# Raw Bass kernel for the conditioned-attention residual block: hand-written semaphores, float32r hi/lo split matmuls, eight chunks of 512 rows

A Trainium2 kernel in raw Bass, reviewed for correctness before it was run.

## The reference

~~~python
import numpy as np
import jax
import jax.numpy as jnp
def _softmax(x, axis=-1):
    return jax.nn.softmax(x, axis=axis)
def _gelu(x):
    return jax.nn.gelu(x, approximate=True)
def _silu(x):
    return jax.nn.silu(x)
def _sigmoid(x):
    return jax.nn.sigmoid(x)
def _layernorm(x, axis=-1, eps=1e-05):
    m = jnp.mean(x, axis=axis, keepdims=True)
    v = jnp.var(x, axis=axis, keepdims=True)
    return (x - m) / jnp.sqrt(v + eps)
def _scatter_add(tgt, idx, src, axis=0):
    return tgt.at[idx].add(src)
def _segment_sum(src, seg, n):
    return jax.ops.segment_sum(src, seg, n)
kernel_name = 'mk_cond_resid_d1_seqx_r2_7f8ea8'
def setup_inputs(seed: int=0):
    np.random.seed(seed)
    _w = jnp.asarray
    def _rec_inputs():
        import jax
        import jax.numpy as jnp
        _rk = jax.random.key(seed)
        x = -5.722e-05 + 0.9998 * jax.random.normal(jax.random.fold_in(_rk, 1), (2, 2048, 512), jnp.float32)
        _lenS = 2048 - jax.random.randint(jax.random.fold_in(_rk, 7), (2,), 0, max(1, 2048 // 4) + 1, jnp.int32)
        _lenS2 = 2048 - jax.random.randint(jax.random.fold_in(_rk, 8), (2,), 0, max(1, 2048 // 4) + 1, jnp.int32)
        cond_1024 = -0.0142567 + 1.00875 * jax.random.normal(jax.random.fold_in(_rk, 11), (2, 512), jnp.float32)
        return (x, cond_1024)
    x, cond_1024 = _rec_inputs()
    def _L0_cond_setup():
        import jax, jax.numpy as jnp
        import numpy as np
        MODEL_DIM = 512
        NUM_HEADS = 16
        HEAD_DIM = MODEL_DIM // NUM_HEADS
        BATCH = 16
        KEY_LEN = 2048
        key = jax.random.key(seed)
        ks = jax.random.split(key, 10)
        u = lambda k, shape: jax.random.uniform(k, shape, jnp.float32, -0.5, 0.5)
        return {'hidden_states': jax.random.normal(ks[0], (BATCH, 1, MODEL_DIM), jnp.float32), 'key_value_states': jax.random.normal(ks[1], (BATCH, KEY_LEN, MODEL_DIM), jnp.float32), 'Wq': u(ks[2], (MODEL_DIM, MODEL_DIM)), 'bq': u(ks[3], (MODEL_DIM,)), 'Wk': u(ks[4], (MODEL_DIM, MODEL_DIM)), 'bk': u(ks[5], (MODEL_DIM,)), 'Wv': u(ks[6], (MODEL_DIM, MODEL_DIM)), 'bv': u(ks[7], (MODEL_DIM,)), 'Wo': u(ks[8], (MODEL_DIM, MODEL_DIM)), 'bo': u(ks[9], (MODEL_DIM,))}
    _L0_cond_all = _L0_cond_setup()
    _L0_cond_in = {k: v for k, v in _L0_cond_all.items() if k in ('Wq', 'bq', 'Wk', 'bk', 'Wv', 'bv', 'Wo', 'bo')}
    del _L0_cond_all
    return {'x': x, 'cond_1024': cond_1024, 'L0_cond_Wq': _L0_cond_in['Wq'], 'L0_cond_bq': _L0_cond_in['bq'], 'L0_cond_Wk': _L0_cond_in['Wk'], 'L0_cond_bk': _L0_cond_in['bk'], 'L0_cond_Wv': _L0_cond_in['Wv'], 'L0_cond_bv': _L0_cond_in['bv'], 'L0_cond_Wo': _L0_cond_in['Wo'], 'L0_cond_bo': _L0_cond_in['bo']}
def reference(x, cond_1024, L0_cond_Wq, L0_cond_bq, L0_cond_Wk, L0_cond_bk, L0_cond_Wv, L0_cond_bv, L0_cond_Wo, L0_cond_bo):
    import jax
    import jax.numpy as jnp
    def _L0_cond_ref(hidden_states, key_value_states, Wq, bq, Wk, bk, Wv, bv, Wo, bo):
        import jax, jax.numpy as jnp
        import numpy as np
        MODEL_DIM = 512
        NUM_HEADS = 16
        HEAD_DIM = MODEL_DIM // NUM_HEADS
        BATCH = 16
        KEY_LEN = 2048
        B, K = (key_value_states.shape[0], key_value_states.shape[1])
        H, Dh = (NUM_HEADS, HEAD_DIM)
        q = hidden_states @ Wq.T + bq
        k = key_value_states @ Wk.T + bk
        v = key_value_states @ Wv.T + bv
        q = q.reshape(B, 1, H, Dh).transpose(0, 2, 1, 3)
        k = k.reshape(B, K, H, Dh).transpose(0, 2, 1, 3)
        v = v.reshape(B, K, H, Dh).transpose(0, 2, 1, 3)
        q = q / jnp.sqrt(jnp.asarray(Dh, q.dtype))
        scores = jnp.einsum('bhqd,bhkd->bhqk', q, k)[:, :, 0, :]
        attn = jnp.clip(scores, 0.0, 1.0)
        context = attn[..., None] * v
        context = context.transpose(0, 2, 1, 3).reshape(B, K, H * Dh)
        output = context @ Wo.T + bo
        return output
    x = x + _L0_cond_ref(cond_1024[:, None, :], x, L0_cond_Wq, L0_cond_bq, L0_cond_Wk, L0_cond_bk, L0_cond_Wv, L0_cond_bv, L0_cond_Wo, L0_cond_bo)
    return x
_drawn_inputs = setup_inputs
def setup_inputs(seed=0):
    import zlib
    import numpy as np
    out = dict(_drawn_inputs(seed))
    spreads = {}
    factors = {'L0_cond_bo': 5.945}
    for name, (base, spread) in spreads.items():
        noise = np.random.default_rng([zlib.crc32(name.encode()), seed]).standard_normal(out[name].shape)
        drawn = base * np.exp(spread * noise) if base else spread * noise
        out[name] = jnp.asarray(drawn.astype(out[name].dtype))
    for name, factor in factors.items():
        out[name] = (out[name] * factor).astype(out[name].dtype)
    return out
~~~

## The kernel

A first version; none has passed the check yet.

The kernel folds the single query into the key weights, so that scores become one small matmul per chunk, and it never materialises K. The value, score and output products run as float32r matmuls on hi and lo parts, to keep near-fp32 accuracy at the faster matmul rate. All of x stays in SBUF: chunks 4 to 7 first stage the raw weights, and each chunk is updated in place and stored. Chunk 0 is prepared tile by tile with the work shared over ScalarE, GpSimd and VectorE, after which a pipelined loop handles two chunks per trip.

~~~python
from contextlib import ExitStack
import numpy as np
import concourse.bass as bass
from concourse import mybir
P = 128
BATCH = 2
LEN = 2048
D = 512
HEADS = 16
HEAD_DIM = D // HEADS
KT = D // P
MT = D // P
NT = D // P
ROWS = 512
PER_BATCH = LEN // ROWS
CHUNKS = BATCH * PER_BATCH
REP = P // HEADS
CHUNK = KT * ROWS
SCALE = float(HEAD_DIM) ** -0.5
ROW_HI, ROW_LO, ROW_SMALL = 0, HEADS, 2 * HEADS
C_SELECT = 0
C_SAME = C_SELECT + P
C_HEAD = C_SAME + P
C_LO = C_HEAD + HEADS
C_ALL = C_LO + 1
F32 = mybir.dt.float32
F32R = mybir.dt.float32r
ALU = mybir.AluOpType
ACT = mybir.ActivationFunctionType
def build(nc, x_t, wv_t, wo_t, wq_t, wk_t, cond_t, columns, constants, out_t):
    with ExitStack() as ctx:
        def sb(name, shape, dtype=F32):
            return ctx.enter_context(nc.sbuf_tensor(name, shape, dtype))
        def sem(name):
            return ctx.enter_context(nc.semaphore(name))
        x_all = sb("x_all", [P, CHUNKS * CHUNK])
        def staged(chunk):
            return x_all[:, chunk * CHUNK:(chunk + 1) * CHUNK].rearrange("p (t n) -> p t n", t=KT)
        wv_raw, wo_raw, wk_raw, wq_raw = (staged(c) for c in (4, 5, 6, 7))
        x_hi = sb("x_hi", [P, BATCH, KT, ROWS], F32R)
        x_lo = sb("x_lo", [P, BATCH, KT, ROWS], F32R)
        wv_hi = sb("wv_hi", [P, KT, D], F32R)
        wv_lo = sb("wv_lo", [P, KT, D], F32R)
        wo_hi = sb("wo_hi", [P, MT, D], F32R)
        wo_lo = sb("wo_lo", [P, MT, D], F32R)
        a_for_hi = sb("a_for_hi", [P, BATCH, KT, P], F32R)
        a_for_lo = sb("a_for_lo", [P, BATCH, KT, P], F32R)
        select = sb("select", [P, P], F32R)
        score_hi = sb("score_hi", [P, ROWS], F32R)
        score_parts = sb("score_parts", [P, ROWS], F32R)
        relu = sb("relu", [P, ROWS])
        attn = sb("attn", [P, ROWS])
        context = sb("context", [P, MT, ROWS])
        ctx_hi = sb("ctx_hi", [P, BATCH, MT, ROWS], F32R)
        ctx_lo = sb("ctx_lo", [P, BATCH, MT, ROWS], F32R)
        cond = sb("cond", [P, KT, BATCH])
        cols = sb("cols", [P, 4, MT])
        const = sb("const", [P, C_ALL])
        q_sum = sb("q_sum", [P, MT, BATCH])
        q_heads = sb("q_heads", [P, MT, BATCH, HEADS])
        bk_q = sb("bk_q", [P, MT, BATCH])
        c_score = sb("c_score", [P, BATCH])
        bq, bk, bv, bo = (cols[:, n, :] for n in range(4))
        def bank(name):
            return ctx.enter_context(nc.psum_tensor(name, [P, 512], F32))
        v_bank = [bank(f"v_bank{m}") for m in range(MT)]
        o_bank = [bank(f"o_bank{n}") for n in range(2)]
        s_bank = bank("s_bank")
        b_bank = bank("b_bank")
        q_psum = o_bank[0][:, 0:MT * BATCH].rearrange("p (m b) -> p m b", m=MT)
        c_psum = o_bank[0][:, 64:64 + BATCH]
        a_psum = o_bank[1][:, 0:KT * BATCH * HEADS].rearrange("p (k b h) -> p k b h", k=KT, b=BATCH)
        wv_loaded = [sem(f"wv_loaded{k}") for k in range(KT)]
        x0_loaded = [sem(f"x0_loaded{k}") for k in range(KT)]
        small_loaded = sem("small_loaded")
        wq_loaded = sem("wq_loaded")
        wk_loaded = sem("wk_loaded")
        wo_loaded = sem("wo_loaded")
        x_loaded = [sem(f"x_loaded{b}") for b in range(BATCH)]
        stored = sem("stored")
        wv_hi_ready, wv_lo_ready = sem("wv_hi_ready"), sem("wv_lo_ready")
        wo_hi_ready, wo_lo_ready = sem("wo_hi_ready"), sem("wo_lo_ready")
        q_done, q_sum_ready, q_ready = sem("q_done"), sem("q_sum_ready"), sem("q_ready")
        a_done, c_done = sem("a_done"), sem("c_done")
        zeros_ready, a_hi_ready, a_ready = sem("zeros_ready"), sem("a_hi_ready"), sem("a_ready")
        c_ready, select_ready = sem("c_ready"), sem("select_ready")
        x_hi_ready, x_lo_ready = sem("x_hi_ready"), sem("x_lo_ready")
        score_done, score_hi_ready, score_parts_ready = sem("score_done"), sem("score_hi_ready"), sem("score_parts_ready")
        spread_done, relu_ready, attn_ready = sem("spread_done"), sem("relu_ready"), sem("attn_ready")
        v_done, context_ready = sem("v_done"), sem("context_ready")
        ctx_hi_ready, ctx_lo_ready = sem("ctx_hi_ready"), sem("ctx_lo_ready")
        o_done, out_ready = sem("o_done"), sem("out_ready")
        def wait(eng, semaphore, count):
            if not isinstance(count, int) or count > 0:
                eng.wait_ge(semaphore, count)
        def x_chunk(c, first=0, tiles=KT):
            return x_all[:, bass.ds(c * CHUNK + first * ROWS, tiles * ROWS)]
        block = ctx.enter_context(nc.Block())
        @block.sync
        def _(sp):
            for k in range(KT):
                sp.dma_start(x_chunk(0, k, 1), x_t[0, :, k * ROWS:(k + 1) * ROWS]).then_inc(x0_loaded[k], 16)
            sp.dma_start(wq_raw, wq_t).then_inc(wq_loaded, 16)
            sp.dma_start(wk_raw, wk_t).then_inc(wk_loaded, 16)
            sp.dma_start(x_chunk(1), x_t[1]).then_inc(x_loaded[1], 16)
            sp.wait_ge(wv_lo_ready, KT)
            sp.wait_ge(wo_lo_ready, MT)
            sp.wait_ge(a_done, 1)
            with sp.Fori(0, PER_BATCH - 1) as i:
                sp.dma_start(x_chunk(2 * i + 2), x_t[bass.ds(2 * i + 2, 1)].rearrange("a p n -> (a p) n")).then_inc(x_loaded[0], 16)
                sp.wait_ge(x_loaded[1], 16 * i + 16)
                sp.dma_start(x_chunk(2 * i + 3), x_t[bass.ds(2 * i + 3, 1)].rearrange("a p n -> (a p) n")).then_inc(x_loaded[1], 16)
                sp.wait_ge(x_loaded[0], 16 * i + 16)
            with sp.Fori(0, CHUNKS - 1) as c:
                sp.wait_ge(out_ready, NT * c + NT)
                sp.dma_start(out_t[bass.ds(c, 1)].rearrange("a p n -> (a p) n"), x_chunk(c)).then_inc(stored, 16)
            for n in range(NT):
                sp.wait_ge(out_ready, NT * (CHUNKS - 1) + n + 1)
                sp.dma_start(out_t[CHUNKS - 1, :, n * ROWS:(n + 1) * ROWS], x_chunk(CHUNKS - 1, n, 1)).then_inc(stored, 16)
            sp.wait_ge(stored, 16 * (CHUNKS - 1 + NT))
        @block.tensor
        def _(pe):
            def product(out, w_hi, w_lo, y_hi, y_lo, first, last):
                pe.matmul(out, w_hi, y_hi, start=first, stop=False)
                pe.matmul(out, w_hi, y_lo, start=False, stop=False)
                return pe.matmul(out, w_lo, y_hi, start=False, stop=last)
            def value_tile(b, m, k):
                at = slice(m * P, (m + 1) * P)
                return product(v_bank[m][:, :], wv_hi[:, k, at], wv_lo[:, k, at],
                               x_hi[:, b, k, :], x_lo[:, b, k, :], k == 0, k == KT - 1)
            def scores(c, b):
                wait(pe, x_lo_ready, KT * c + KT)
                wait(pe, score_parts_ready, c)
                for k in range(KT):
                    pe.matmul(s_bank[:, :], a_for_hi[:, b, k, :], x_hi[:, b, k, :], start=k == 0, stop=False)
                    mm = pe.matmul(s_bank[:, :], a_for_lo[:, b, k, :], x_lo[:, b, k, :], start=False, stop=k == KT - 1)
                mm.then_inc(score_done, 1)
            def values(c, b, m):
                wait(pe, context_ready, MT * (c - 1) + m + 1)
                for k in range(KT):
                    mm = value_tile(b, m, k)
                mm.then_inc(v_done, 1)
            def spread(c):
                wait(pe, score_parts_ready, c + 1)
                wait(pe, relu_ready, c)
                pe.matmul(b_bank[:, :], select[:, :], score_parts[:, :], start=True, stop=True).then_inc(spread_done, 1)
            def outputs(c, b):
                wait(pe, ctx_lo_ready, MT * c + MT)
                for n in range(NT):
                    wait(pe, out_ready, NT * c + n - 1)
                    at = slice(n * P, (n + 1) * P)
                    for m in range(MT):
                        mm = product(o_bank[n % 2][:, :], wo_hi[:, m, at], wo_lo[:, m, at],
                                     ctx_hi[:, b, m, :], ctx_lo[:, b, m, :], m == 0, m == MT - 1)
                    mm.then_inc(o_done, 1)
            def step(c, b):
                scores(c, b)
                values(c, b, 0)
                spread(c)
                for m in range(1, MT):
                    values(c, b, m)
                outputs(c - 1, 1 - b)
            for k in range(KT):
                if k == KT - 1:
                    pe.wait_ge(wq_loaded, 16)
                    pe.wait_ge(small_loaded, 48)
                    for m in range(MT):
                        for t in range(KT):
                            mm = pe.matmul(q_psum[:, m, :], wq_raw[:, t, m * P:(m + 1) * P], cond[:, t, :],
                                           start=t == 0, stop=t == KT - 1)
                    mm.then_inc(q_done, 1)
                pe.wait_ge(wv_lo_ready, k + 1)
                pe.wait_ge(x_lo_ready, k + 1)
                for m in range(MT):
                    mm = value_tile(0, m, k)
                    if k == KT - 1:
                        mm.then_inc(v_done, 1)
            pe.wait_ge(wk_loaded, 16)
            pe.wait_ge(q_ready, 2)
            for k in range(KT):
                for m in range(MT):
                    mm = pe.matmul(a_psum[:, k, :, :], wk_raw[:, m, k * P:(k + 1) * P], q_heads[:, m, :, :],
                                   start=m == 0, stop=m == MT - 1)
            mm.then_inc(a_done, 1)
            for m in range(MT):
                mm = pe.matmul(c_psum, const[:, C_SAME:C_SAME + P], bk_q[:, m, :], start=m == 0, stop=m == MT - 1)
            mm.then_inc(c_done, 1)
            pe.wait_ge(a_ready, 2 * BATCH)
            scores(0, 0)
            pe.wait_ge(select_ready, 1)
            spread(0)
            pe.wait_ge(c_ready, 1)
            pe.wait_ge(wo_lo_ready, MT)
            step(1, 1)
            with pe.Fori(0, PER_BATCH - 1) as i:
                for b in range(BATCH):
                    step(2 * i + 2 + b, b)
            outputs(CHUNKS - 1, 1)
        @block.scalar
        def _(act):
            for k in range(KT):
                act.dma_start(wv_raw[:, k, :], wv_t[:, k, :]).then_inc(wv_loaded[k], 16)
            for to, of in ((cond[:, :, :], cond_t), (cols[:, :, :], columns), (const[:, :], constants)):
                act.dma_start(to, of).then_inc(small_loaded, 16)
            act.dma_start(wo_raw, wo_t).then_inc(wo_loaded, 16)
            for k in range(KT):
                act.wait_ge(wv_loaded[k], 16)
                nc.scalar.copy(wv_hi[:, k, :], wv_raw[:, k, :]).then_inc(wv_hi_ready, 1)
            act.wait_ge(wo_loaded, 16)
            for m in range(MT):
                nc.scalar.copy(wo_hi[:, m, :], wo_raw[:, m, :]).then_inc(wo_hi_ready, 1)
            act.wait_ge(c_ready, 1)
            def step(c, b):
                wait(act, score_done, c + 1)
                wait(act, score_parts_ready, c)
                nc.scalar.copy(score_hi[:, :], s_bank[:, :]).then_inc(score_hi_ready, 1)
                wait(act, spread_done, c + 1)
                wait(act, attn_ready, c)
                nc.scalar.activation(relu[:, :], b_bank[:, :], ACT.Relu, bias=c_score[:, b:b + 1]).then_inc(relu_ready, 1)
                for m in range(MT):
                    wait(act, context_ready, MT * c + m + 1)
                    if m == 0:
                        wait(act, o_done, NT * (c - 1))
                    nc.scalar.copy(ctx_hi[:, b, m, :], context[:, m, :]).then_inc(ctx_hi_ready, 1)
            step(0, 0)
            step(1, 1)
            with act.Fori(0, PER_BATCH - 1) as i:
                for b in range(BATCH):
                    step(2 * i + 2 + b, b)
        @block.gpsimd
        def _(pool):
            for k in range(KT):
                pool.wait_ge(x0_loaded[k], 16)
                nc.gpsimd.tensor_copy(x_hi[:, 0, k, :], x_chunk(0, k, 1)).then_inc(x_hi_ready, 1)
            nc.gpsimd.memset(a_for_hi[:, :, :, :].bitcast(F32), 0.0).then_inc(zeros_ready, 1)
            nc.gpsimd.memset(a_for_lo[:, :, :, :].bitcast(F32), 0.0).then_inc(zeros_ready, 1)
            pool.wait_ge(small_loaded, 48)
            nc.gpsimd.tensor_copy(select[:, :], const[:, C_SELECT:C_SELECT + P]).then_inc(select_ready, 1)
            def cut(c, b, landed):
                pool.wait_ge(x_loaded[b], landed)
                wait(pool, v_done, MT * (c - 1))
                nc.gpsimd.tensor_copy(x_hi[:, b, :, :], x_chunk(c)).then_inc(x_hi_ready, KT)
                wait(pool, x_hi_ready, KT * c + KT)
                nc.gpsimd.tensor_tensor(x_lo[:, b, :, :], x_chunk(c), x_hi[:, b, :, :].bitcast(F32),
                                        ALU.subtract).then_inc(x_lo_ready, KT)
            cut(1, 1, 16)
            with pool.Fori(0, PER_BATCH - 1) as i:
                for b in range(BATCH):
                    cut(2 * i + 2 + b, b, 16 * i + 16 * (b + 1))
        @block.vector
        def _(dve):
            def lo_part(to, of, hi):
                return nc.vector.tensor_tensor(to, of, hi.bitcast(F32), ALU.subtract)
            for k in range(KT):
                dve.wait_ge(wv_hi_ready, k + 1)
                lo_part(wv_lo[:, k, :], wv_raw[:, k, :], wv_hi[:, k, :]).then_inc(wv_lo_ready, 1)
                dve.wait_ge(x_hi_ready, k + 1)
                lo_part(x_lo[:, 0, k, :], x_chunk(0, k, 1), x_hi[:, 0, k, :]).then_inc(x_lo_ready, 1)
            dve.wait_ge(q_done, 1)
            dve.wait_ge(small_loaded, 48)
            nc.vector.tensor_tensor(q_sum[:, :, :], q_psum, bq.unsqueeze(2).to_broadcast([P, MT, BATCH]),
                                    ALU.add).then_inc(q_sum_ready, 1)
            dve.wait_ge(q_sum_ready, 1)
            nc.vector.scalar_tensor_tensor(
                out=q_heads[:, :, :, :].rearrange("p m b h -> p (m b) h"),
                in0=q_sum[:, :, :].rearrange("p m b -> p (m b)").unsqueeze(2).to_broadcast([P, MT * BATCH, HEADS]),
                scalar=SCALE, in1=const[:, C_HEAD:C_HEAD + HEADS].unsqueeze(1).to_broadcast([P, MT * BATCH, HEADS]),
                op0=ALU.mult, op1=ALU.mult).then_inc(q_ready, 1)
            nc.vector.scalar_tensor_tensor(
                out=bk_q[:, :, :], in0=q_sum[:, :, :], scalar=SCALE,
                in1=bk.unsqueeze(2).to_broadcast([P, MT, BATCH]), op0=ALU.mult, op1=ALU.mult).then_inc(q_ready, 1)
            dve.wait_ge(a_done, 1)
            dve.wait_ge(zeros_ready, 2)
            for b in range(BATCH):
                a = a_psum[:, :, b, :]
                hi = a_for_hi[:, b, :, ROW_HI:ROW_HI + HEADS]
                nc.vector.tensor_copy(hi, a).then_inc(a_hi_ready, 1)
                nc.vector.tensor_copy(a_for_hi[:, b, :, ROW_LO:ROW_LO + HEADS], a)
                nc.vector.tensor_copy(a_for_lo[:, b, :, ROW_HI:ROW_HI + HEADS], a)
                nc.vector.tensor_copy(a_for_lo[:, b, :, ROW_LO:ROW_LO + HEADS], a).then_inc(a_ready, 1)
                dve.wait_ge(a_hi_ready, b + 1)
                lo_part(a_for_hi[:, b, :, ROW_SMALL:ROW_SMALL + HEADS], a, hi).then_inc(a_ready, 1)
            dve.wait_ge(c_done, 1)
            nc.vector.tensor_copy(c_score[:, :], c_psum).then_inc(c_ready, 1)
            def split_scores(c):
                wait(dve, score_hi_ready, c + 1)
                wait(dve, spread_done, c)
                nc.vector.scalar_tensor_tensor(
                    out=score_parts[:, :], in0=score_hi[:, :].bitcast(F32), scalar=const[:, C_LO:C_LO + 1],
                    in1=s_bank[:, :], op0=ALU.mult, op1=ALU.add).then_inc(score_parts_ready, 1)
            def lo_of_context(c, b, m):
                wait(dve, ctx_hi_ready, MT * c + m + 1)
                lo_part(ctx_lo[:, b, m, :], context[:, m, :], ctx_hi[:, b, m, :]).then_inc(ctx_lo_ready, 1)
            def contexts(c, b):
                wait(dve, relu_ready, c + 1)
                nc.vector.tensor_scalar(attn[:, :], relu[:, :], 1.0, None, ALU.min).then_inc(attn_ready, 1)
                wait(dve, attn_ready, c + 1)
                for m in range(MT):
                    wait(dve, v_done, MT * c + m + 1)
                    nc.vector.scalar_tensor_tensor(
                        out=context[:, m, :], in0=v_bank[m][:, :], scalar=bv[:, m:m + 1], in1=attn[:, :],
                        op0=ALU.add, op1=ALU.mult).then_inc(context_ready, 1)
                    if m >= 1:
                        lo_of_context(c, b, m - 1)
                lo_of_context(c, b, MT - 1)
            def add_outputs(c):
                for n in range(NT):
                    wait(dve, o_done, NT * c + n + 1)
                    x_tile = x_chunk(c, n, 1)
                    nc.vector.scalar_tensor_tensor(
                        out=x_tile, in0=o_bank[n % 2][:, :], scalar=bo[:, n:n + 1], in1=x_tile,
                        op0=ALU.add, op1=ALU.add).then_inc(out_ready, 1)
            def step(c, b):
                split_scores(c)
                contexts(c, b)
                add_outputs(c - 1)
            split_scores(0)
            for m in range(MT):
                dve.wait_ge(wo_hi_ready, m + 1)
                lo_part(wo_lo[:, m, :], wo_raw[:, m, :], wo_hi[:, m, :]).then_inc(wo_lo_ready, 1)
            contexts(0, 0)
            step(1, 1)
            with dve.Fori(0, PER_BATCH - 1) as i:
                for b in range(BATCH):
                    step(2 * i + 2 + b, b)
            add_outputs(CHUNKS - 1)
def constant_columns():
    const = np.zeros((P, C_ALL), np.float32)
    p = np.arange(P)
    head = p // REP
    for first in (ROW_HI, ROW_LO, ROW_SMALL):
        const[first:first + HEADS, C_SELECT:C_SELECT + P] = np.arange(HEADS)[:, None] == head[None, :]
    const[:, C_SAME:C_SAME + P] = head[:, None] == head[None, :]
    const[:, C_HEAD:C_HEAD + HEADS] = head[:, None] == np.arange(HEADS)[None, :]
    const[ROW_LO:ROW_LO + HEADS, C_LO] = -1.0
    return const
def by_value_tile(w):
    w = w.reshape(HEADS, MT, REP, *w.shape[1:])
    return np.moveaxis(w, 1, 2).reshape(P, MT, *w.shape[3:])
def kernel(x, cond_1024, L0_cond_Wq, L0_cond_bq, L0_cond_Wk, L0_cond_bk, L0_cond_Wv, L0_cond_bv, L0_cond_Wo,
           L0_cond_bo):
    import concourse.bacc as bacc
    from concourse.bass_utils import run_bass_kernel_spmd
    x, cond, Wq, bq, Wk, bk, Wv, bv, Wo, bo = (
        np.asarray(a) for a in (x, cond_1024, L0_cond_Wq, L0_cond_bq, L0_cond_Wk, L0_cond_bk, L0_cond_Wv,
                                L0_cond_bv, L0_cond_Wo, L0_cond_bo))
    def in_by_out(w):
        w = by_value_tile(w).reshape(P, MT, KT, P)
        return w.transpose(3, 2, 1, 0).reshape(P, KT, D)
    laid = {
        "x_t": x.reshape(BATCH, PER_BATCH, ROWS, KT, P).transpose(1, 0, 4, 3, 2).reshape(CHUNKS, P, CHUNK),
        "wv_t": in_by_out(Wv),
        "wo_t": by_value_tile(Wo.T),
        "wq_t": in_by_out(Wq),
        "wk_t": by_value_tile(Wk),
        "cond_t": cond.reshape(BATCH, KT, P).transpose(2, 1, 0),
        "columns": np.stack([by_value_tile(bq), by_value_tile(bk), by_value_tile(bv), bo.reshape(NT, P).T], axis=1),
        "constants": constant_columns(),
    }
    laid = {name: np.ascontiguousarray(a) for name, a in laid.items()}
    nc = bacc.Bacc("TRN2", target_bir_lowering=False, num_devices=1)
    ins = [nc.dram_tensor(name, a.shape, mybir.dt.from_np(a.dtype), kind="ExternalInput").ap()
           for name, a in laid.items()]
    out = nc.dram_tensor("out_t", (CHUNKS, P, CHUNK), F32, kind="ExternalOutput").ap()
    build(nc, *ins, out)
    r = run_bass_kernel_spmd(nc, [laid], core_ids=[0])
    out = r.results[0]["out_t"].reshape(PER_BATCH, BATCH, P, NT, ROWS)
    return out.transpose(1, 0, 4, 3, 2).reshape(BATCH, LEN, D)
~~~

## The check

The check is the build for the chip, then a run in the instruction-level simulator with its race detector on. The run must end, and the outputs must be finite and agree with the reference within bounds. The ways it can end:

A. it passes
B. a data race: two accesses to the same memory (SBUF, PSUM or DRAM) that nothing orders, a PSUM bank conflict among them
C. a semaphore race: a wait that different increments can meet, or an increment or clear that is not ordered with a wait and can change what the wait sees
D. deadlock or hang: instructions wait on each other for ever, whether the build finds the cycle, the simulator stops, or the run times out
E. NaN or inf turns up in an output or on the way
F. wrong values: finite, but they differ from the reference by more than the check allows
G. a read of memory that was never written or still holds another tile's data, or an access out of bounds
H. the build refuses the kernel: no space, an operand or instruction that the hardware rules do not allow, or a check of the builder such as low-precision accumulation
I. the chip stops the program with an error

## The review, before the run

**Layout and maths.** `by_value_tile` puts feature h·32+m·8+r at partition h·8+r of tile m, so `p // REP` is the head in every tile. `in_by_out`, `wo_t`, `wk_t`, `x_t` and the final transpose agree with this. Rows HI, LO and SMALL of `score_parts` give round(s), s−round(s) and the a_lo term, and `select` adds them. Rows 48 to 127 are zeroed by the memsets. Scale, biases, clip and residual match the reference.

**Space.** SBUF is about 187 KiB per partition. PSUM uses exactly eight banks. About 43 semaphores are used.

**PSUM.**
- `s_bank`: ScalarE reads, then VectorE after `score_hi_ready`. The next write waits for `score_parts_ready` ≥ c. Safe.
- `b_bank`: `relu_ready` ≥ c guards the rewrite. Safe.
- `v_bank[m]`: `MT * (c - 1) + m + 1` on `context_ready`. Safe.
- `o_bank[n % 2]`: tile NT·c+n needs tile NT·c+n−2 read, which is `NT * c + n - 1`. Safe.
- The early q, a and c products in the o banks are read before `q_ready`, `a_ready` and `c_ready`.
- No VectorE operation takes two PSUM inputs.

**SBUF reuse.**
- `ctx_hi[b]` waits for `o_done` ≥ NT·(c−1), and `ctx_lo` follows through `ctx_hi_ready`. Safe.
- `context`, `relu`, `attn`, `score_hi` and `score_parts` each have a return wait.
- Staging slots 4 to 7 are overwritten only after `wv_lo_ready`, `wo_lo_ready` and `a_done`.
- `x_hi[0]` for chunk 2 looks doubtful, since `v_done` reaches 4 before `scores(0, 0)` reads it. However, the chunk 2 load waits for `wo_lo_ready` ≥ 4. VectorE raises that only after `split_scores(0)`, hence after `score_done`. Closed.

**DMA counts.** Each `x_loaded[b]` has one load in flight at a time, and the Pool thresholds 16i+16 and 16i+32 are right. `small_loaded` ≥ 48 and `stored` ≥ 176 both need every increment.

**Deadlock.** PE, ScalarE and VectorE orders were walked for c = 0, 1 and a general c. Each wait is met by an earlier step of the other engine.

**Least trusted: `x_lo_ready`.** It is the one compute semaphore with two producing engines.
- VectorE raises it by 1 per tile of chunk 0: `lo_part(x_lo[:, 0, k, :], ...).then_inc(x_lo_ready, 1)`.
- Pool raises it by 4 for chunk 1 inside `cut(1, 1, 16)`: `.then_inc(x_lo_ready, KT)`.

PE consumes it in the prologue with `pe.wait_ge(x_lo_ready, k + 1)`, thresholds 1 to 4, and again in `scores(0, 0)` with 4.

What holds Pool's +4 back until VectorE's four increments are done? `cut(1, 1, 16)` waits for `x_loaded[1]` ≥ 16, whose DMA SP issues with no wait in front. `wait(pool, v_done, MT * (c - 1))` has count 0 at c = 1 and emits nothing. The `x_hi_ready` ≥ 8 wait counts Pool's own increments. Before that, Pool waits only for `x0_loaded` and `small_loaded`. VectorE is not in that chain.

VectorE, for its part, must also wait for the `wv_hi` copies. If it has finished one tile when Pool finishes chunk 1, the value is 5. PE then passes the ≥ 4 wait and may read `x_lo[:, 0, 3, :]` unwritten.

DMA order makes this unlikely in time: chunk 1 is queued behind wq and wk, so values would probably come out right. The ordering is still absent, and thresholds 1 to 4 can be met by either producer. A race detector that checks which increments can satisfy a wait should object. From c = 2 on, the load that Pool waits for, issued only after `wo_lo_ready` ≥ 4, restores the order, and thresholds of 8 and above need both producers.

**Builder doubts.** Pool's `tensor_copy(x_hi[:, b, :, :], x_chunk(c))` pairs a [P,4,512] view with [P,2048]. The memset reaches a float32r tensor through `bitcast(F32)`. Compute increments of 4 are unusual. Any of these might be refused, but nothing shown says so.

**Numerics.** Only the lo·lo terms are dropped, so the error is small.

Chances: A 0.20, B 0.07, C 0.46, D 0.03, E 0.01, F 0.04, G 0.02, H 0.16, I 0.01.

Forecast: C.

## The result

The version failed with a semaphore race.

~~~text
SemaphoreRace: Pool (I-834) increments semaphore 130:x_lo_ready from 4 to 8 and is not ordered after PE (I-139)'s wait for it >= 1, which can be met by DVE (I-893) (incremented it to 1) and also by this update: on hardware the wait may pass after either.
~~~

## The repair

A later version passed the same check. Against the failing version:

~~~diff
--- before.py
+++ after.py
@@ -76,7 +76,7 @@
         wq_loaded = sem("wq_loaded")
         wk_loaded = sem("wk_loaded")
         wo_loaded = sem("wo_loaded")
-        x_loaded = [sem(f"x_loaded{b}") for b in range(BATCH)]
+        x_loaded = sem("x_loaded")
         stored = sem("stored")
         wv_hi_ready, wv_lo_ready = sem("wv_hi_ready"), sem("wv_lo_ready")
         wo_hi_ready, wo_lo_ready = sem("wo_hi_ready"), sem("wo_lo_ready")
@@ -84,6 +84,7 @@
         a_done, c_done = sem("a_done"), sem("c_done")
         zeros_ready, a_hi_ready, a_ready = sem("zeros_ready"), sem("a_hi_ready"), sem("a_ready")
         c_ready, select_ready = sem("c_ready"), sem("select_ready")
+        x0_hi_ready, x0_lo_ready = sem("x0_hi_ready"), sem("x0_lo_ready")
         x_hi_ready, x_lo_ready = sem("x_hi_ready"), sem("x_lo_ready")
         score_done, score_hi_ready, score_parts_ready = sem("score_done"), sem("score_hi_ready"), sem("score_parts_ready")
         spread_done, relu_ready, attn_ready = sem("spread_done"), sem("relu_ready"), sem("attn_ready")
@@ -102,15 +103,13 @@
                 sp.dma_start(x_chunk(0, k, 1), x_t[0, :, k * ROWS:(k + 1) * ROWS]).then_inc(x0_loaded[k], 16)
             sp.dma_start(wq_raw, wq_t).then_inc(wq_loaded, 16)
             sp.dma_start(wk_raw, wk_t).then_inc(wk_loaded, 16)
-            sp.dma_start(x_chunk(1), x_t[1]).then_inc(x_loaded[1], 16)
+            sp.dma_start(x_chunk(1), x_t[1]).then_inc(x_loaded, 16)
             sp.wait_ge(wv_lo_ready, KT)
             sp.wait_ge(wo_lo_ready, MT)
             sp.wait_ge(a_done, 1)
-            with sp.Fori(0, PER_BATCH - 1) as i:
-                sp.dma_start(x_chunk(2 * i + 2), x_t[bass.ds(2 * i + 2, 1)].rearrange("a p n -> (a p) n")).then_inc(x_loaded[0], 16)
-                sp.wait_ge(x_loaded[1], 16 * i + 16)
-                sp.dma_start(x_chunk(2 * i + 3), x_t[bass.ds(2 * i + 3, 1)].rearrange("a p n -> (a p) n")).then_inc(x_loaded[1], 16)
-                sp.wait_ge(x_loaded[0], 16 * i + 16)
+            with sp.Fori(2, CHUNKS) as c:
+                sp.wait_ge(x_loaded, 16 * c - 16)
+                sp.dma_start(x_chunk(c), x_t[bass.ds(c, 1)].rearrange("a p n -> (a p) n")).then_inc(x_loaded, 16)
             with sp.Fori(0, CHUNKS - 1) as c:
                 sp.wait_ge(out_ready, NT * c + NT)
                 sp.dma_start(out_t[bass.ds(c, 1)].rearrange("a p n -> (a p) n"), x_chunk(c)).then_inc(stored, 16)
@@ -129,7 +128,7 @@
                 return product(v_bank[m][:, :], wv_hi[:, k, at], wv_lo[:, k, at],
                                x_hi[:, b, k, :], x_lo[:, b, k, :], k == 0, k == KT - 1)
             def scores(c, b):
-                wait(pe, x_lo_ready, KT * c + KT)
+                wait(pe, x_lo_ready, c)
                 wait(pe, score_parts_ready, c)
                 for k in range(KT):
                     pe.matmul(s_bank[:, :], a_for_hi[:, b, k, :], x_hi[:, b, k, :], start=k == 0, stop=False)
@@ -170,7 +169,7 @@
                                            start=t == 0, stop=t == KT - 1)
                     mm.then_inc(q_done, 1)
                 pe.wait_ge(wv_lo_ready, k + 1)
-                pe.wait_ge(x_lo_ready, k + 1)
+                pe.wait_ge(x0_lo_ready, k + 1)
                 for m in range(MT):
                     mm = value_tile(0, m, k)
                     if k == KT - 1:
@@ -231,22 +230,22 @@
         def _(pool):
             for k in range(KT):
                 pool.wait_ge(x0_loaded[k], 16)
-                nc.gpsimd.tensor_copy(x_hi[:, 0, k, :], x_chunk(0, k, 1)).then_inc(x_hi_ready, 1)
+                nc.gpsimd.tensor_copy(x_hi[:, 0, k, :], x_chunk(0, k, 1)).then_inc(x0_hi_ready, 1)
             nc.gpsimd.memset(a_for_hi[:, :, :, :].bitcast(F32), 0.0).then_inc(zeros_ready, 1)
             nc.gpsimd.memset(a_for_lo[:, :, :, :].bitcast(F32), 0.0).then_inc(zeros_ready, 1)
             pool.wait_ge(small_loaded, 48)
             nc.gpsimd.tensor_copy(select[:, :], const[:, C_SELECT:C_SELECT + P]).then_inc(select_ready, 1)
-            def cut(c, b, landed):
-                pool.wait_ge(x_loaded[b], landed)
+            def cut(c, b):
+                pool.wait_ge(x_loaded, 16 * c)
                 wait(pool, v_done, MT * (c - 1))
-                nc.gpsimd.tensor_copy(x_hi[:, b, :, :], x_chunk(c)).then_inc(x_hi_ready, KT)
-                wait(pool, x_hi_ready, KT * c + KT)
+                nc.gpsimd.tensor_copy(x_hi[:, b, :, :], x_chunk(c)).then_inc(x_hi_ready, 1)
+                pool.wait_ge(x_hi_ready, c)
                 nc.gpsimd.tensor_tensor(x_lo[:, b, :, :], x_chunk(c), x_hi[:, b, :, :].bitcast(F32),
-                                        ALU.subtract).then_inc(x_lo_ready, KT)
-            cut(1, 1, 16)
+                                        ALU.subtract).then_inc(x_lo_ready, 1)
+            cut(1, 1)
             with pool.Fori(0, PER_BATCH - 1) as i:
                 for b in range(BATCH):
-                    cut(2 * i + 2 + b, b, 16 * i + 16 * (b + 1))
+                    cut(2 * i + 2 + b, b)
         @block.vector
         def _(dve):
             def lo_part(to, of, hi):
@@ -254,8 +253,8 @@
             for k in range(KT):
                 dve.wait_ge(wv_hi_ready, k + 1)
                 lo_part(wv_lo[:, k, :], wv_raw[:, k, :], wv_hi[:, k, :]).then_inc(wv_lo_ready, 1)
-                dve.wait_ge(x_hi_ready, k + 1)
-                lo_part(x_lo[:, 0, k, :], x_chunk(0, k, 1), x_hi[:, 0, k, :]).then_inc(x_lo_ready, 1)
+                dve.wait_ge(x0_hi_ready, k + 1)
+                lo_part(x_lo[:, 0, k, :], x_chunk(0, k, 1), x_hi[:, 0, k, :]).then_inc(x0_lo_ready, 1)
             dve.wait_ge(q_done, 1)
             dve.wait_ge(small_loaded, 48)
             nc.vector.tensor_tensor(q_sum[:, :, :], q_psum, bq.unsqueeze(2).to_broadcast([P, MT, BATCH]),
~~~

## Which parts matter

Each of these was run through the same check:

- the repair without its part at lines 132 to 173 (from `wait(pe, x_lo_ready, KT * c + KT)`) of the failing version: failed with a data race ("RaceCondition: Single-core race (core 0) / READ(x_lo) without proper synchronization with prior op WRITE(x_lo) which is DVE instruction #2, but this READ is only synchronized with DVE instructions through #1. / Prior Instruction I-867 : DVE TensorTensor wait:S[x0_hi_ready]>=1 out=[dt.float32r@x_lo_set:[[4096, 128], [1, 512]]] in=[dt.float32@x_all_set:[[16384, 128], [1, 512]], dt.float32@x_hi_set:[[4096, 128], [1, 512]]] op=AluOpType.subtract  update:S[x0_lo_ready]++1")
- the repair without its part at lines 234 to 234 (from `nc.gpsimd.tensor_copy(x_hi[:, 0, k, :], x_chunk(0, k, 1)).then_inc(x_h`) of the failing version: failed with a data race ("RaceCondition: Single-core race (core 0) / READ(x_hi) without proper synchronization with prior op WRITE(x_hi) which is Pool instruction #12, but this READ is only synchronized with Pool instructions through #5. / Prior Instruction I-809 :  PL TensorCopy wait:S[x_loaded]>=16 out=[dt.float32r@x_hi_set+2048:[[4096, 128], [1, 2048]]] in=[dt.float32@x_all_set+2048:[[16384, 128], [1, 2048]]]  update:S[x_hi_ready]++1")

## Why

**The fault.** `x_lo_ready` is raised by two engines, and nothing orders GpSimd's first increment against the waits meant for VectorE's.

- VectorE raises it by 1 per tile of chunk 0: `lo_part(x_lo[:, 0, k, :], x_chunk(0, k, 1), x_hi[:, 0, k, :]).then_inc(x_lo_ready, 1)`, four times.
- GpSimd raises it by `KT`, which is 4, per later chunk inside `cut`, first in `cut(1, 1, 16)`.
- PE waits for it in the prologue with `pe.wait_ge(x_lo_ready, k + 1)`, thresholds 1 to 4, and in `scores` with `KT * c + KT`.

The wait `>= 1` in the message can only be the prologue at k = 0, because `scores` never asks for less than 4. The update "from 4 to 8" is GpSimd's first, for chunk 1: VectorE supplies exactly 4, and every other GpSimd step starts at 8 or above.

Before that update GpSimd waits for `x0_loaded`, `small_loaded`, `x_loaded[1]` and its own `x_hi_ready`. `wait(pool, v_done, MT * (c - 1))` has count 0 at c = 1 and emits nothing. SP issues the chunk 1 load with no wait in front of it. So no path runs from PE's wait, or from VectorE's increments, to GpSimd's update, and either increment could satisfy the wait.

In the simulated run VectorE's four had arrived first, since the value stood at 4. The objection is to the missing order, not to the order observed.

**What the repair does.** VectorE now raises `x0_lo_ready`, and the prologue waits on it. GpSimd alone raises `x_lo_ready`, by 1 per chunk, and `scores` waits for `c`. At c = 0 that wait vanishes. PE has by then passed `x0_lo_ready` ≥ 4 in its own order, so chunk 0 is still covered. Each wait on these two semaphores now has one producing engine, which cures the ambiguity and does not merely silence the check.

The runs of parts agree:

- Without the PE lines, PE still waits on `x_lo_ready`, which only GpSimd now raises. The tool reports a read of `x_lo` synchronised with VectorE only through #1. VectorE's #1 is the `wv_lo` part for k = 0, and #2 is the `x_lo` part for k = 0.
- Without the `x0_hi_ready` line on GpSimd, chunk 0's four increments land on `x_hi_ready`. That lets `pool.wait_ge(x_hi_ready, c)` pass before the chunk copy is done. The reader must be GpSimd's own subtract, because VectorE and PE are then blocked behind `x0_hi_ready`.

The second part is needed because the repair moved VectorE's wait to `x0_hi_ready` and changed the counting of `x_hi_ready` to one per chunk. In the failing version only GpSimd raises `x_hi_ready`, so that semaphore did not cause this message.

The merge of the two `x_loaded` semaphores and the rewritten SP loop do not touch `x_lo_ready`. By the code they have nothing to do with the fault.

**A smaller repair, not run.** Give VectorE `x0_lo_ready`, make the prologue wait on it, and change the `scores` wait to `KT * c`. Keep GpSimd's +4, `x_hi_ready` and the loads as they were.

**Not settled.** The tool's output shows one complaint, so the failing version may hold others. No run shows the old `x_loaded` pair together with the split of `x_lo_ready`. It is also not shown whether ordering GpSimd's update after VectorE's four increments alone would satisfy the checker.

## On a chip

By the code, yes, if GpSimd finished chunk 1 before VectorE finished chunk 0: PE could pass its wait and multiply `x_lo[:, 0, k, :]` before it was fully written. The wait for `wv_lo_ready` ≥ k + 1 narrows the window, since VectorE raises that just before its `x_lo` part for the same k, but does not close it. The chunk 1 load is queued behind `wq` and `wk`, and the simulated run had VectorE first, so harm is probably rare; but the Trainium skill's page "DMA: Bandwidth & Descriptors" says completion is not FIFO per issuing engine, so queue position is no guarantee. No chip run is shown.

## The review in hindsight

The review was right and named the cause. The deciding step was asking who raises `x_lo_ready`, finding two engines, and then asking "What holds Pool's +4 back until VectorE's four increments are done?" It checked each wait in front of GpSimd's update and noticed that `wait(pool, v_done, MT * (c - 1))` emits nothing at c = 1. That is the gap the tool reports.

It also predicted that values would probably come out right in time while the ordering was absent, which fits the reported step from 4 to 8. It worked its example on the ≥ 4 wait, while the tool named the ≥ 1 wait; both lie in the range of thresholds it gave.

The builder doubts, such as the increment of 4 and the `bitcast(F32)` memset, came to nothing: the program was built and ran as far as the race detector. They carried 0.16 for H, although the review itself said that "nothing shown says so".

## What to carry to other kernels

For every counting semaphore, list the engines and DMAs that raise it. Where there is more than one, show for each wait that it needs every increment or that the other producers' increments cannot arrive early, or give each producer its own semaphore.
Evaluate guards such as `MT * (c - 1)` at the first trip: a count of zero emits no wait, so the first peeled iteration may be the only unordered one.
When a semaphore is split or its unit of counting changes, move every producer and waiter together; both partial versions of this repair turned into data races.
